# A change to a kernel

A Trainium2 kernel in Tile for eight cores. Each change is traced through the code before it is run; then its result is given, and at the end why.

## The inputs

From the reference program:

~~~python
kernel_name = 'mk_flamingo_gated_d2_seqx_r8_84c07f'
~~~

The reference program's inputs, by name, type and shape, before any split over the cores:

~~~text
x: bfloat16 [8, 256, 128]
ctx_1024: bfloat16 [8, 256, 128]
g_xattn: bfloat16 [2]
g_ffn: bfloat16 [2]
L0_xattn_WK: bfloat16 [128, 128]
L0_xattn_WQ: bfloat16 [128, 128]
L0_xattn_WV: bfloat16 [128, 128]
L0_ffn_clip_x: bfloat16 [1]
L0_ffn_clip_down: bfloat16 [1]
L0_ffn_w_gate: bfloat16 [352, 128]
L0_ffn_w_up: bfloat16 [352, 128]
L0_ffn_w_down: bfloat16 [128, 352]
L1_xattn_Wq: bfloat16 [128, 128]
L1_xattn_bq: bfloat16 [128]
L1_xattn_Wk: bfloat16 [128, 128]
L1_xattn_bk: bfloat16 [128]
L1_xattn_Wv: bfloat16 [128, 128]
L1_xattn_bv: bfloat16 [128]
L1_xattn_We: bfloat16 [128, 128]
L1_xattn_be: bfloat16 [128]
L1_ffn_gate_w: bfloat16 [128, 8]
L1_ffn_gate_b: bfloat16 [8]
L1_ffn_w1: bfloat16 [8, 128, 512]
L1_ffn_b1: bfloat16 [8, 512]
L1_ffn_w2: bfloat16 [8, 512, 128]
L1_ffn_b2: bfloat16 [8, 128]
~~~

## The kernel

This version passes the check below.

~~~python
from contextlib import ExitStack
import concourse.bass as bass
import concourse.bass_isa as bass_isa
from concourse import mybir
A = mybir.AluOpType
F = mybir.ActivationFunctionType
X = mybir.AxisListType.X
f32 = mybir.dt.float32
bf = mybir.dt.bfloat16
f16 = mybir.dt.float16
R16 = 1536.0
LIMIT = 60.0 ** 2 / 160
EXPSET = "natural_log_exp_and_others"
def input_shard_spec():
    b = (("core_a", "core_b", "hbm"), None, None)
    return {"x": b, "ctx_1024": b}
def kernel(tc, ins, outs):
    nc = tc.nc
    out = outs[0]
    P = 128
    D = 128
    V_, S_, T_, G_ = nc.vector, nc.scalar, nc.tensor, nc.gpsimd
    with tc.sbuf_pool(name="c", bufs=1) as cp, tc.psum_pool(name="ps", bufs=1) as pp, tc.manual_schedule(), ExitStack() as late:
        _n = [0]
        def sb(shape, dt=f32, name=None):
            _n[0] += 1
            return cp.tile(shape, dt, name=name or f"s{_n[0]}", tag=f"t{_n[0]}")
        def big(shape, dt=f32):
            _n[0] += 1
            return pp.tile(shape, dt, name=f"b{_n[0]}", tag="big", bufs=2)
        def small(shape, dt=f32):
            _n[0] += 1
            return sp_[0].tile(shape, dt, name=f"m{_n[0]}", tag="small", bufs=len(sp_) + 2)
        wz = sb([P, 512], bf, "wz")
        nc.vector.memset(wz[:], 0.0)
        early = ExitStack()
        sp_ = [early.enter_context(tc.psum_pool(name="ps1", bufs=1))]
        pwarm = sp_[0].tile([P, 512], f32, name="pwarm", tag="warm", bufs=1)
        def warm(*cols):
            for n in cols:
                T_.matmul(pwarm[:, 0:n], lhsT=wz[:, 0:P], rhs=wz[:, 0:n], start=True, stop=True)
        def load(eng, shape, src, dt=bf, name=None):
            t = sb(shape, dt, name)
            eng.dma_start(out=t[:], in_=src)
            return t
        def tr(dst, src, idn):
            T_.transpose(out=dst, in_=src, identity=idn)
        def mm(o, l, r, start=True, stop=True):
            T_.matmul(o, lhsT=l, rhs=r, start=start, stop=stop)
        g1 = sb([P, 8], f32, "g1")
        g2 = sb([P, 8], f32, "g2")
        ev = [sb([P, 8, D], bf, f"ev{t}") for t in range(2)]
        XY = mybir.AxisListType.XY
        sy, sc_ = nc.sync, nc.scalar
        x = load(sy, [P, 2, D], ins["x"][0].rearrange("(t p) d -> p t d", p=P), name="x")
        ctx = load(sc_, [P, 2, D], ins["ctx_1024"][0].rearrange("(t p) d -> p t d", p=P), name="ctx")
        wq = load(sy, [P, D], ins["L0_xattn_WQ"][:, :], name="wq")
        wk = load(sc_, [P, D], ins["L0_xattn_WK"][:, :], name="wk")
        S_.preload_act_table_set(EXPSET)
        cv = sb([P, 6], bf, "cv")
        wg = sb([P, 3, D], bf, "wg")
        wu = sb([P, 3, D], bf, "wu")
        wd = sb([P, 384], bf, "wd")
        V_.memset(wg[96:128, 2, :], 0.0)
        V_.memset(wu[96:128, 2, :], 0.0)
        V_.memset(wd[:, 352:384], 0.0)
        wv = load(sy, [P, D], ins["L0_xattn_WV"][:, :], name="wv")
        def small_load(j):
            k, n, o = (("g_xattn", 2, 0), ("g_ffn", 2, 2), ("L0_ffn_clip_x", 1, 4), ("L0_ffn_clip_down", 1, 5))[j]
            G_.dma_start(out=cv[:, o:o + n], in_=ins[k][:].unsqueeze(0).broadcast_to([P, n]))
        for w, k in ((wg, "L0_ffn_w_gate"), (wu, "L0_ffn_w_up")):
            sy.dma_start(out=w[:, 0:2, :], in_=ins[k][0:256].rearrange("(c p) d -> p c d", p=P))
            sy.dma_start(out=w[0:96, 2, :], in_=ins[k][256:352])
        sy.dma_start(out=wd[:, 0:352], in_=ins["L0_ffn_w_down"][:, :])
        w1 = sb([P, 8, 512], bf, "w1")
        w2 = sb([P, 8, 4, D], bf, "w2")
        def w1_load(hh):
            e = slice(hh * 4, hh * 4 + 4)
            sy.dma_start(out=w1[:, e, :], in_=ins["L1_ffn_w1"][e].rearrange("e d h -> d e h"))
        def w2_load(hh):
            e = slice(hh * 4, hh * 4 + 4)
            sy.dma_start(out=w2[:, e, :, :], in_=ins["L1_ffn_w2"][e].rearrange("e (p c) d -> p e c d", c=4))
        w1_load(0)
        b1 = load(sy, [1, 4096], ins["L1_ffn_b1"][:, :].flatten().unsqueeze(0))
        wk1 = load(sy, [P, D], ins["L1_xattn_Wk"][:, :])
        wq1 = load(sy, [P, D], ins["L1_xattn_Wq"][:, :])
        rows = sb([1, 384], bf, "rows")
        sy.dma_start(out=rows[:, 256:384], in_=ins["L1_xattn_bq"][:].unsqueeze(0))
        bqk = sb([P, 1], bf, "bqk")
        sy.dma_start(out=bqk[:, 0:1], in_=ins["L1_xattn_bq"][:].unsqueeze(1))
        w1_load(1)
        wv1 = load(sy, [P, D], ins["L1_xattn_Wv"][:, :])
        sy.dma_start(out=rows[:, 0:128], in_=ins["L1_xattn_bv"][:].unsqueeze(0))
        w2_load(0)
        w2_load(1)
        we1 = load(sy, [P, D], ins["L1_xattn_We"][:, :])
        sy.dma_start(out=rows[:, 128:256], in_=ins["L1_xattn_be"][:].unsqueeze(0))
        gw = load(sy, [P, 8], ins["L1_ffn_gate_w"][:, :])
        gbb = load(sy, [P, 8], ins["L1_ffn_gate_b"][:].unsqueeze(0).broadcast_to([P, 8]))
        b2 = load(sy, [8, D], ins["L1_ffn_b2"][:, :])
        ident = sb([P, P], bf, "ident")
        identf = sb([P, P], f32, "identf")
        for i in (ident, identf):
            G_.memset(i[:], 0.0)
            G_.affine_select(out=i[:], in_=i[:], pattern=[[-1, P]], compare_op=A.not_equal, fill=1.0, base=0, channel_multiplier=1)
        identh = sb([P, P], f16, "identh")
        V_.tensor_copy(out=identh[:], in_=ident[:])
        small_load(0)
        mask = sb([P, 256], bf, "mask")
        G_.memset(mask[:], 0.0)
        G_.affine_select(out=mask[:, 128:256], in_=mask[:, 128:256], pattern=[[-1, P]], compare_op=A.is_ge, fill=-1e30, base=0, channel_multiplier=1)
        maskT = sb([P, 256], bf, "maskT")
        G_.memset(maskT[:], 0.0)
        G_.affine_select(out=maskT[:, 128:256], in_=maskT[:, 128:256], pattern=[[1, P]], compare_op=A.is_ge, fill=-1e30, base=0, channel_multiplier=-1)
        for j in range(1, 4):
            small_load(j)
        eps = sb([P, 1], f32, "eps")
        V_.memset(eps[:], 1e-5)
        ones = sb([P, P], bf, "ones")
        V_.memset(ones[:], 1.0)
        nhalf = sb([P, 1], f32, "nhalf")
        V_.memset(nhalf[:], -0.5)
        rep = sb([P, 2, 8], f32, "rep")
        V_.memset(rep[:], 3e38)
        posw = sb([1, P], bf, "posw")
        V_.memset(posw[:], 1.0 / 128)
        ve = sb([P, 2, 16, 9], bf, "ve")
        G_.memset(ve[:], 1.0)
        V0 = sb([P, 2, 129], f32, "V0")
        V_.memset(V0[:, :, 128:129], 1.0)
        km = sb([P, 16, 256], bf, "km")
        def km_ones(r, h0):
            G_.tensor_copy(out=km[r:r + 64, h0:h0 + 8, :], in_=ident[r:r + 64, r:r + 8].unsqueeze(2).broadcast_to([64, 8, 256]))
        V_.memset(km[0:64, 0:8, :], 0.0)
        km_ones(64, 0)
        qA = [sb([P, P], bf) for t in range(2)]
        qB = [sb([P, P], bf) for t in range(2)]
        mpad = sb([P, P], bf, "mpad")
        blk = sb([P, 16], bf, "blk")
        V_.tensor_reduce(out=blk[:], in_=ident[:].rearrange("p (h e) -> p h e", h=16), axis=X, op=A.max)
        dumr = sb([P, 1], f32, "dumr")
        G_.partition_all_reduce(dumr[:], nhalf[:], 128, bass_isa.ReduceOp.max)
        cen = sb([P, P], bf, "cen")
        V_.tensor_scalar_add(out=cen[:], in0=ident[:], scalar1=-1.0 / 128)
        def ln_stats(src, mv):
            st = sb([P, 6], f32)
            V_.bn_stats(out=st[:], in_=src)
            V_.bn_aggr(out=mv, in_=st[:])
        def ln_rs(var, rs):
            l = sb([P, 2], f32)
            n = var.shape[1]
            S_.activation(l[:, 0:n], var, F.Ln, bias=eps[:, 0:1])
            S_.activation(rs, l[:, 0:n], F.Exp, scale=-0.5)
        def ln_pool(var, rs):
            l = sb([P, 1], f32)
            G_.tensor_tensor(out=l[:], in0=var, in1=eps[:, 0:1], op=A.add)
            G_.tensor_tensor(out=rs, in0=l[:], in1=nhalf[:, 0:1], op=A.pow)
        def ln_out(dst, src, mv, rs):
            V_.tensor_scalar(out=dst, in0=src, scalar1=mv[:, 0:1], scalar2=rs, op0=A.subtract, op1=A.mult)
        TS = [slice(0, P), slice(P, 256)]
        warm(512, 512, 512, 512, 512, 128)
        pT = small([P, 256], bf)
        for t in range(2):
            tr(pT[:, TS[t]], ctx[:, t, :], ident[:])
        warm(256)
        pW = small([P, P], bf)
        tr(pW[:], wk[:], ident[:])
        mv0 = sb([P, 2, 2], f32, "mv0")
        st = [sb([P, 6], f32) for t in range(2)]
        for t in range(2):
            V_.bn_stats(out=st[t][:], in_=x[:, t, :])
        for t in range(2):
            V_.bn_aggr(out=mv0[:, t, :], in_=st[t][:])
        ctxT = sb([P, 256], bf, "ctxT")
        V_.tensor_copy(out=ctxT[:], in_=pT[:])
        rs0 = sb([P, 2], f32, "rs0")
        ln_rs(mv0[:, :, 1], rs0[:])
        wkT = sb([P, P], f32, "wkT")
        V_.tensor_copy(out=wkT[:], in_=pW[:])
        pQ = small([P, 256])
        mm(pQ[:], wq[:], ctxT[:])
        pV = big([P, 2, D])
        for t in range(2):
            mm(pV[:, t, :], ctxT[:, TS[t]], wv[:])
        ST = big([P, 2, 512])
        mm(ST[:, 0, 0:128], ident[:], maskT[:, 128:256], True, False)
        mm(ST[:, 1, 0:256], ident[:], maskT[:], True, False)
        warm(256)
        xh = [sb([P, D], f32) for t in range(2)]
        for t in range(2):
            ln_out(xh[t][:], x[:, t, :], mv0[:, t, :], rs0[:, t:t + 1])
        QT = sb([P, 256], f32, "QT")
        S_.mul(out=QT[:], in_=pQ[:], mul=1.0 / 128 ** 0.5)
        pX = [small([P, P]), small([P, P])]
        pG = small([P, 256])
        tr(pX[0][:], xh[0][:], identf[:])
        mm(pG[:], wkT[:], QT[:])
        tr(pX[1][:], xh[1][:], identf[:])
        class QW:
            def __init__(self, w):
                self.w = w
                self.am, self.s, self.inv = (sb([P, 3], f32) for _ in range(3))
                self.t16 = [sb([P, D], f16) for _ in range(3)]
                self.wi = [sb([P, D], bf) for _ in range(3)]
            def absmax(self):
                V_.tensor_reduce(out=self.am[:], in_=self.w[:], axis=X, op=A.max, apply_absolute_value=True)
            def scales(self):
                V_.tensor_scalar(out=self.s[:], in0=self.am[:], scalar1=1e-30, scalar2=1.0 / 127, op0=A.max, op1=A.mult)
                V_.reciprocal(out=self.inv[:], in_=self.s[:])
            def round(self):
                for c in range(3):
                    S_.activation(self.t16[c][:], self.w[:, c, :], F.Copy, scale=self.inv[:, c:c + 1], bias=R16)
            def ints(self):
                for c in range(3):
                    V_.tensor_scalar_add(out=self.wi[c][:], in0=self.t16[c][:], scalar1=-R16)
            def turn(self):
                self.pw = small([P, 384], bf)
                for c in range(3):
                    tr(self.pw[:, c * P:(c + 1) * P], self.wi[c][:], ident[:])
        qg, qu = QW(wg), QW(wu)
        qg.absmax()
        xhT = sb([P, 256], f32, "xhT")
        for t in range(2):
            V_.tensor_copy(out=xhT[:, TS[t]], in_=pX[t][:])
        GT = sb([P, 256], f32, "GT")
        S_.copy(out=GT[:], in_=pG[:])
        S = [small([P, 256]) for t in range(2)]
        mm(S[0][:, 0:128], ident[:], mask[:, 128:256], True, False)
        mm(S[1][:], ident[:], mask[:], True, False)
        warm(128)
        mm(S[0][:, 0:128], GT[:, TS[0]], xhT[:, TS[0]], False, True)
        mm(S[1][:], GT[:, TS[1]], xhT[:], False, True)
        mm(ST[:, 0, 0:128], xhT[:, TS[0]], GT[:, TS[0]], False, False)
        mm(ST[:, 1, 0:128], xhT[:, TS[0]], GT[:, TS[1]], False, False)
        mm(ST[:, 1, 128:256], xhT[:, TS[1]], GT[:, TS[1]], False, False)
        ex = sb([P, 6], f32, "ex")
        cr = sb([P, 6], f32, "cr")
        th = sb([P, 4], f32, "th")
        S_.activation(ex[:, 0:4], cv[:, 0:4], F.Exp, scale=2.0)
        V_.tensor_scalar_add(out=cr[:, 0:4], in0=ex[:, 0:4], scalar1=1.0)
        V_.reciprocal(out=cr[:, 0:4], in_=cr[:, 0:4])
        V_.tensor_scalar(out=th[:], in0=cr[:, 0:4], scalar1=-2.0, scalar2=1.0, op0=A.mult, op1=A.add)
        S_.activation(V0[:, :, 0:128], pV[:], F.Copy, scale=th[:, 0:1])
        mx = [sb([P, 1], f32) for t in range(2)]
        PT = [sb([P, (t + 1) * P], f32) for t in range(2)]
        dg = [sb([P, P], bf) for t in range(2)]
        for t in range(2):
            V_.reduce_max(out=mx[t][:], in_=S[t][:, 0:(t + 1) * P], axis=X)
        for t in range(2):
            V_.tensor_scalar(out=dg[t][:], in0=ident[:], scalar1=mx[t][:], scalar2=-1.0, op0=A.mult, op1=A.mult)
        warm(128)
        for t in range(2):
            w = t + 1
            mm(ST[:, t, 0:w * P], ones[:], dg[t][:].unsqueeze(1).broadcast_to([P, w, P]), False, True)
        for t in range(2):
            S_.activation(PT[t][:], ST[:, t, 0:(t + 1) * P], F.Exp)
        w1p = sb([P, 8, 4, P], bf, "w1p")
        def w1mm(e):
            pb = big([P, 2, 512])
            for i in range(2):
                mm(pb[:, i, :], cen[:], w1[:, e + i, :], True, False)
            for i in range(2):
                mm(pb[:, i, :], posw[:], b1[:, (e + i) * 512:(e + i + 1) * 512], False, True)
            return pb
        def w1copy(e, pb):
            S_.copy(out=w1p[:, e:e + 2, :, :], in_=pb[:].rearrange("q e (p c) -> q e c p", c=4))
        pb0 = w1mm(0)
        w1copy(0, pb0)
        qg.scales()
        qu.absmax()
        S_.activation(ex[:, 4:6], cv[:, 4:6], F.Exp, scale=-1.0)
        bqs = sb([1, P], bf, "bqs")
        V_.tensor_scalar_mul(out=bqs[:], in0=rows[:, 256:384], scalar1=1.0 / 32 ** 0.5)
        O = [small([P, 129]) for t in range(2)]
        mm(O[0][:], PT[0][:], V0[:, 0, :])
        mm(O[1][:], PT[1][:, 0:128], V0[:, 0, :], True, False)
        mm(O[1][:], PT[1][:, 128:256], V0[:, 1, :], False, True)
        pb2_ = w1mm(2)
        qg.round()
        qu.scales()
        qu.round()
        dam, dsc, dinv = (sb([P, 1], f32) for _ in range(3))
        V_.tensor_reduce(out=dam[:], in_=wd[:], axis=X, op=A.max, apply_absolute_value=True)
        rr = [sb([P, 1], f32) for t in range(2)]
        x1 = [sb([P, D], f32) for t in range(2)]
        for t in range(2):
            V_.reciprocal(out=rr[t][:], in_=O[t][:, 128:129])
            V_.scalar_tensor_tensor(out=x1[t][:], in0=O[t][:, 0:128], scalar=rr[t][:], in1=x[:, t, :], op0=A.mult, op1=A.add)
        pk = small([P, 256])
        mm(pk[:], wk1[:], ctxT[:])
        pgm = small([P, P])
        mm(pgm[:], wq1[:], wq1[:], True, False)
        mm(pgm[:], bqs[:], bqs[:], False, True)
        pb4 = w1mm(4)
        bqf = sb([P, 1], f32, "bqf")
        kb = sb([P, 256], bf, "kb")
        x1c = sb([P, 2, D], f32, "x1c")
        x1h = [sb([P, D], f32) for t in range(2)]
        mv1 = sb([P, 2, 2], f32, "mv1")
        rs1 = sb([P, 2], f32, "rs1")
        ax = sb([P, 2], f32, "ax")
        ay = sb([P, 2], f32, "ay")
        az = sb([P, 1], f32, "az")
        st = [sb([P, 6], f32) for t in range(2)]
        wgT = sb([P, 384], bf, "wgT")
        wuT = sb([P, 384], bf, "wuT")
        sg = sb([P, 2], f32, "sg")
        thh = sb([P, 1], f32, "thh")
        for t in range(2):
            V_.bn_stats(out=st[t][:], in_=x1[t][:])
        for t in range(2):
            V_.bn_aggr(out=mv1[:, t, :], in_=st[t][:])
        ln_rs(mv1[:, :, 1], rs1[:])
        w1copy(2, pb2_)
        for t in range(2):
            V_.tensor_scalar(out=x1c[:, t, :], in0=x1[t][:], scalar1=mv1[:, t, 0:1], scalar2=None, op0=A.subtract)
        V_.tensor_scalar_add(out=cr[:, 4:6], in0=ex[:, 4:6], scalar1=1.0)
        V_.tensor_reduce(out=ax[:], in_=x1c[:], axis=X, op=A.max, apply_absolute_value=True)
        V_.reciprocal(out=cr[:, 4:6], in_=cr[:, 4:6])
        V_.tensor_mul(out=ay[:], in0=ax[:], in1=rs1[:])
        V_.tensor_scalar_mul(out=sg[:], in0=cr[:, 4:6], scalar1=1.0 / 127)
        V_.tensor_scalar_mul(out=thh[:], in0=th[:, 3:4], scalar1=0.5)
        V_.tensor_scalar(out=az[:], in0=ay[:, 0:1], scalar1=ay[:, 1:2], scalar2=sg[:, 0:1], op0=A.max, op1=A.mult)
        with tc.collective(replica_groups=[list(range(8))], shared_outs=[g1[:], g2[:], ev[0][:], ev[1][:]], sems=4) as cc:
            s_1, s_2, s_3, s_4 = cc.sems
            def gsend(m, dst, sem):
                ma = sb([P, 1], f32)
                G_.partition_all_reduce(ma[:], m, 128, bass_isa.ReduceOp.max)
                cc.remote_dma_broadcast_einops(dst[:], ma[:], remote_sem=sem, repeat="R p c -> S p (R c)")
            def grecv(dst, sem):
                cc.wait_inc(sem, 16, acquire=[dst[:]])
                g = sb([P, 1], f32)
                gi = sb([P, 1], f32)
                V_.reduce_max(out=g[:], in_=dst[:], axis=X)
                V_.reciprocal(out=gi[:], in_=g[:])
                return g, gi
            gsend(az[:], g1, s_1)
            S_.activation(kb[:], pk[:], F.Copy, scale=1.0 / 8 ** 0.5)
            gs, gm, gks, prod = sb([P, P]), sb([P, P], bf), sb([P, 256]), sb([P, 256], bf)
            S_.copy(out=gs[:], in_=pgm[:])
            G_.tensor_tensor(out=gm[:].rearrange("p (h e) -> p h e", h=16), in0=gs[:].rearrange("p (h e) -> p h e", h=16), in1=blk[:].unsqueeze(2).broadcast_to([P, 16, 8]), op=A.mult)
            G_.memset(km[64:128, 8:16, :], 0.0)
            km_ones(0, 8)
            G_.memset(mpad[:], 0.0)
            for t in range(2):
                G_.memset(qA[t][64:128, :], 0.0)
                G_.memset(qB[t][0:64, :], 0.0)
            for hd in range(16):
                r = slice(8 * hd, 8 * hd + 8)
                sy.dma_start(out=km[r, hd, :], in_=kb[r, :])
            for t in range(2):
                V_.tensor_scalar_mul(out=x1h[t][:], in0=x1c[:, t, :], scalar1=rs1[:, t:t + 1])
            pX = small([P, 256])
            for t in range(2):
                tr(pX[:, TS[t]], x1h[t][:], identf[:])
            qg.ints()
            qu.ints()
            qg.turn()
            qu.turn()
            pgk = small([P, 256])
            mm(pgk[:], gm[:], kb[:])
            pb6 = w1mm(6)
            warm(512)
            t16 = sb([P, 384], f16)
            wdq = sb([P, 384], bf)
            V_.tensor_scalar(out=dsc[:], in0=dam[:], scalar1=1e-30, scalar2=1.0 / 127, op0=A.max, op1=A.mult)
            x1T = sb([P, 256], f32, "x1T")
            S_.copy(out=x1T[:], in_=pX[:])
            S_.copy(out=wgT[:], in_=qg.pw[:])
            V_.reciprocal(out=dinv[:], in_=dsc[:])
            V_.tensor_copy(out=wuT[:], in_=qu.pw[:])
            S_.activation(t16[:], wd[:], F.Copy, scale=dinv[:, 0:1], bias=R16)
            S_.copy(out=gks[:], in_=pgk[:])
            G_.tensor_tensor(out=prod[:], in0=gks[:], in1=kb[:], op=A.mult)
            S_.preload_act_table(F.Silu)
            gx, gxi = grecv(g1, s_1)
            xq = sb([P, 256], f16, "xq")
            xqc = sb([P, 256], f16, "xqc")
            xqb = sb([P, 256], bf, "xqb")
            V_.tensor_scalar(out=xq[:], in0=x1T[:], scalar1=gxi[:], scalar2=R16, op0=A.mult, op1=A.add)
            sxg = sb([P, 3], f32, "sxg")
            V_.tensor_scalar_mul(out=sxg[:], in0=qg.s[:], scalar1=gx[:])
            V_.tensor_scalar(out=xqc[:], in0=xq[:], scalar1=R16 + 127, scalar2=R16 - 128, op0=A.min, op1=A.max)
            V_.tensor_scalar_add(out=xqb[:], in0=xqc[:], scalar1=-R16)
            pgu = [small([P, 2, 256]) for c in range(3)]
            for c in range(3):
                cs = slice(c * P, (c + 1) * P)
                mm(pgu[c][:, 0, :], wgT[:, cs], xqb[:])
                mm(pgu[c][:, 1, :], wuT[:, cs], xqb[:])
            sil = [sb([P, 256], f32) for c in range(3)]
            h = [sb([P, 256], f32) for c in range(3)]
            ah = [sb([P, 1], f32) for c in range(5)]
            def hmul(c):
                S_.activation(sil[c][:], pgu[c][:, 0, :], F.Silu, scale=sxg[:, c:c + 1])
                V_.scalar_tensor_tensor(out=h[c][:], in0=pgu[c][:, 1, :], scalar=qu.s[:, c:c + 1], in1=sil[c][:], op0=A.mult, op1=A.mult)
            def hmax(c):
                V_.tensor_reduce(out=ah[c][:], in_=h[c][:], axis=X, op=A.max, apply_absolute_value=True)
            hmul(0)
            hmul(1)
            hmax(0)
            hmul(2)
            hmax(1)
            hmax(2)
            V_.tensor_max(out=ah[3][:], in0=ah[0][:], in1=ah[1][:])
            V_.tensor_scalar(out=ah[4][:], in0=ah[2][:], scalar1=ah[3][:], scalar2=sg[:, 1:2], op0=A.max, op1=A.mult)
            w1copy(4, pb4)
            S_.copy(out=bqf[:, 0:1], in_=bqk[:, 0:1])
            w1copy(6, pb6)
            S_.preload_act_table_set(EXPSET)
            pv = small([P, 2, D])
            for t in range(2):
                mm(pv[:, t, :], ctxT[:, TS[t]], wv1[:], True, False)
                mm(pv[:, t, :], ones[0:1, :], rows[:, 0:128], False, True)
            gsend(ah[4][:], g2, s_2)
            V_.tensor_scalar(out=wdq[:], in0=t16[:], scalar1=-R16, scalar2=dsc[:, 0:1], op0=A.add, op1=A.mult)
            pw = small([P, 384], bf)
            for c in range(3):
                tr(pw[:, c * P:(c + 1) * P], wdq[:, c * P:(c + 1) * P], ident[:])
            pf = small([16, 256])
            mm(pf[:], blk[:], prod[:])
            warm(512, 512, 512)
            wdT = sb([P, 3, D], bf, "wdT")
            S_.copy(out=ve[:, :, :, 0:8], in_=pv[:].rearrange("p t (h e) -> p t h e", h=16))
            V_.tensor_copy(out=wdT[:], in_=pw[:].rearrange("p (c d) -> p c d", c=3))
            gh, ghi = grecv(g2, s_2)
            hq = [sb([P, 256], f16) for c in range(3)]
            hqc = [sb([P, 256], f16) for c in range(3)]
            hqb = [sb([P, 256], bf) for c in range(3)]
            pd = [small([P, D]) for t in range(2)]
            S_.activation(hq[1][:], h[1][:], F.Copy, scale=ghi[:], bias=R16)
            S_.activation(hq[2][:], h[2][:], F.Copy, scale=ghi[:], bias=R16)
            V_.tensor_scalar(out=hq[0][:], in0=h[0][:], scalar1=ghi[:], scalar2=R16, op0=A.mult, op1=A.add)
            so = sb([P, 1], f32, "so")
            def clip(c):
                V_.tensor_scalar(out=hqc[c][:], in0=hq[c][:], scalar1=R16 + 127, scalar2=R16 - 128, op0=A.min, op1=A.max)
            def unbias(c):
                V_.tensor_scalar_add(out=hqb[c][:], in0=hqc[c][:], scalar1=-R16)
            clip(0)
            V_.tensor_scalar(out=so[:], in0=gh[:], scalar1=gx[:], scalar2=th[:, 2:3], op0=A.mult, op1=A.mult)
            unbias(0)
            clip(1)
            clip(2)
            unbias(1)
            unbias(2)
            for c in range(3):
                for t in range(2):
                    mm(pd[t][:], hqb[c][:, TS[t]], wdT[:, c, :], c == 0, c == 2)
                if c < 2:
                    warm(256)
            warm(512, 512)
            fm, f1, safe = sb([16, 1]), sb([1, 1]), sb([1, 1], mybir.dt.int32)
            V_.reduce_max(out=fm[:], in_=pf[:], axis=X)
            x2 = [sb([P, D], f32) for t in range(2)]
            x2h = [sb([P, D], bf) for t in range(2)]
            mv2 = [sb([P, 2], f32) for t in range(2)]
            rs2 = [sb([P, 1], f32) for t in range(2)]
            st = [sb([P, 6], f32) for t in range(2)]
            x2T = [sb([P, P], bf) for t in range(2)]
            for t in range(2):
                V_.scalar_tensor_tensor(out=x2[t][:], in0=pd[t][:], scalar=so[:], in1=x1[t][:], op0=A.mult, op1=A.add)
            for t in range(2):
                V_.bn_stats(out=st[t][:], in_=x2[t][:])
            pf1 = small([1, 16])
            mm(pf1[:], fm[:], identf[0:16, 0:16])
            warm(512, 512, 512)
            for t in range(2):
                V_.bn_aggr(out=mv2[t][:], in_=st[t][:])
                ln_rs(mv2[t][:, 1:2], rs2[t][:])
            V_.reduce_max(out=f1[:], in_=pf1[:], axis=X)
            V_.tensor_scalar(out=safe[:], in0=f1[:], scalar1=LIMIT, scalar2=None, op0=A.is_le)
            ok = nc.values_load(safe[:], engines=(mybir.EngineType.PE, mybir.EngineType.DVE), min_val=0, max_val=1, skip_runtime_bounds_check_because="a comparison gives 0 or 1")
            for t in range(2):
                ln_out(x2h[t][:], x2[t][:], mv2[t][:], rs2[t][:])
            def make_q(t):
                pX = small([P, P], bf)
                tr(pX[:], x2h[t][:], ident[:])
                warm(256)
                V_.tensor_copy(out=x2T[t][:], in_=pX[:])
                pq = small([P, P])
                mm(pq[:], wq1[:], x2T[t][:])
                warm(256)
                V_.tensor_scalar_add(out=qA[t][0:64, :], in0=pq[0:64, :], scalar1=bqf[0:64, 0:1])
                V_.tensor_scalar_add(out=qB[t][64:128, :], in0=pq[64:128, :], scalar1=bqf[64:128, 0:1])
            mxs = sb([P, 16], f32, "mxs")
            def shift(t):
                with tc.If(ok < 1, preferred_fallthrough_block=False):
                    for hp in range(8):
                        ps = small([P, 2, 256])
                        for i in range(2):
                            mm(ps[:, i, :], (qA if hp < 4 else qB)[t][:], km[:, hp * 2 + i, :])
                        V_.reduce_max(out=mxs[:, hp * 2:hp * 2 + 2], in_=ps[:], axis=X)
                    V_.tensor_scalar_mul(out=mpad[:, 64:72], in0=mxs[:, 0:8], scalar1=-1.0)
                    V_.tensor_scalar_mul(out=mpad[:, 0:8], in0=mxs[:, 8:16], scalar1=-1.0)
                    pX = small([P, P], bf)
                    tr(pX[:], mpad[:], ident[:])
                    V_.tensor_copy(out=qA[t][64:72, :], in_=pX[64:72, :])
                    V_.tensor_copy(out=qB[t][0:8, :], in_=pX[0:8, :])
            make_q(0)
            shift(0)
            at = sb([P, 2, D], bf, "at")
            ri = sb([P, 2, 16], f32, "ri")
            def two(shape, dt=f32):
                return [sb(shape, dt) for t in range(2)]
            atT, x3, x3h, x3T1 = two([P, P], bf), two([P, D]), two([P, D], f16), two([P, P], f16)
            mv3, rs3, m8, sgm, msk, nmid, Wt = two([P, 2]), two([P, 1]), two([P, 8]), two([P, 8]), two([P, 8]), two([P, 1]), two([P, 8])
            lg = two([P, 8])
            acc2 = two([P, D])
            WtT, acc, ob = two([8, P], bf), two([P, D]), two([P, D], bf)
            gwp = sb([P, 8], f32, "gwp")
            gwh = sb([P, 2, 8], bf, "gwh")
            def gwprep():
                pb = small([P, 8])
                mm(pb[:], cen[:], gw[:])
                V_.scalar_tensor_tensor(out=gwp[:], in0=gbb[:], scalar=1.0 / 128, in1=pb[:], op0=A.mult, op1=A.add)
                V_.tensor_copy(out=gwh[:, 0, :], in_=gwp[:])
                V_.tensor_sub(out=gwh[:, 1, :], in0=gwp[:], in1=gwh[:, 0, :])
            units = [(t, jp, ip) for t in range(2) for jp in range(2) for ip in range(2)]
            scs, ees, po = {}, {}, {}
            def scores(u):
                t, jp, ip = u
                ts = slice(t * P, (t + 1) * P)
                sc = scs[u] = big([P, 2, 2, 2, P])
                for ii in range(2):
                    for jj in range(2):
                        hd = (ip * 2 + ii) * 4 + jp * 2 + jj
                        for kt in range(2):
                            mm(sc[:, ii, jj, kt, :], km[:, hd, kt * P:(kt + 1) * P], (qA if hd < 8 else qB)[t][:])
                _n[0] += 1
                ee = ees[u] = cp.tile([P, 2, 2, 2, P], bf, name=f"ee{_n[0]}", tag="ee", bufs=3)
                S_.activation(ee[:], sc[:], F.Exp)
            def pv_(u):
                t, jp, ip = u
                if jp == 0 and ip == 0:
                    po[t] = small([P, 16, 9])
                for ii in range(2):
                    for jj in range(2):
                        hd = (ip * 2 + ii) * 4 + jp * 2 + jj
                        for kt in range(2):
                            mm(po[t][:, hd, :], ees[u][:, ii, jj, kt, :], ve[:, kt, hd, :], kt == 0, kt == 1)
            def attn_norm(t):
                if t == 0:
                    V_.reciprocal(out=ri[:, t, :], in_=po[t][:, :, 8])
                V_.tensor_mul(out=at[:, t, :].rearrange("p (h e) -> p h e", h=16), in0=po[t][:, :, 0:8], in1=ri[:, t, :].unsqueeze(2).broadcast_to([P, 16, 8]))
            def attn_turn(t):
                pX = small([P, P], bf)
                tr(pX[:], at[:, t, :], ident[:])
                V_.tensor_copy(out=atT[t][:], in_=pX[:])
            def attn_out(t):
                pe_ = small([P, D])
                mm(pe_[:], ones[0:1, :], rows[:, 128:256], True, False)
                mm(pe_[:], atT[t][:], we1[:], False, True)
                V_.scalar_tensor_tensor(out=x3[t][:], in0=pe_[:], scalar=th[:, 1:2], in1=x2[t][:], op0=A.mult, op1=A.add)
                ln_stats(x3[t][:], mv3[t][:])
                ln_pool(mv3[t][:, 1:2], rs3[t][:])
            def x3_norm(t):
                ln_out(x3h[t][:], x3[t][:], mv3[t][:], rs3[t][:])
            def x3_turn(t):
                pX = small([P, P], f16)
                tr(pX[:], x3h[t][:], identh[:])
                V_.tensor_scalar_add(out=x3T1[t][:], in0=pX[:], scalar1=1.0)
            def gates(t):
                pgt = small([P, 8])
                mm(pgt[:], x3T1[t][:], gwh[:, 0, :], True, False)
                mm(pgt[:], x3T1[t][:], gwh[:, 1, :], False, True)
                V_.tensor_copy(out=lg[t][:], in_=pgt[:])
                yield
                V_.max(out=m8[t][:], in_=lg[t][:])
                V_.tensor_scalar(out=nmid[t][:], in0=m8[t][:, 0:1], scalar1=m8[t][:, 1:2], scalar2=-0.5, op0=A.add, op1=A.mult)
                S_.activation(sgm[t][:], lg[t][:], F.Tanh, bias=nmid[t][:])
                V_.tensor_copy(out=rep[:, t, 0:2], in_=m8[t][:, 0:2])
                V_.match_replace(out=msk[t][:], in_to_replace=rep[:, t, :], in_values=lg[t][:], imm_value=-3e38)
                V_.tensor_scalar(out=msk[t][:], in0=msk[t][:], scalar1=-3e38, scalar2=thh[:, 0:1], op0=A.is_equal, op1=A.mult)
                yield
            def weights(t):
                V_.scalar_tensor_tensor(out=Wt[t][:], in0=sgm[t][:], scalar=1.0, in1=msk[t][:], op0=A.add, op1=A.mult)
            def weights_turn(t):
                pwt = small([8, P])
                tr(pwt[:], Wt[t][:], identf[:])
                V_.tensor_copy(out=WtT[t][:], in_=pwt[:])
            def b2add(t):
                pb2 = small([P, D])
                mm(pb2[:], WtT[t][:], b2[:])
                V_.tensor_add(out=acc2[t][:], in0=pb2[:], in1=acc2[t][:])
            hgs = {}
            def up(t, ep):
                ph = big([P, 2, 4, P])
                for ee in range(2):
                    for c in range(4):
                        mm(ph[:, ee, c, :], w1p[:, ep * 2 + ee, c, :], x3T1[t][:])
                _n[0] += 1
                hg = hgs[t, ep] = cp.tile([P, 2, 4, P], bf, name=f"hg{_n[0]}", tag="hg", bufs=3)
                S_.activation(hg[:], ph[:], F.Gelu)
            def down(t, ep):
                for ee in range(2):
                    py = small([P, D])
                    e = ep * 2 + ee
                    for c in range(4):
                        mm(py[:], hgs[t, ep][:, ee, c, :], w2[:, e, c, :], c == 0, c == 3)
                    if e == 1:
                        V_.tensor_scalar_mul(out=acc2[t][:], in0=py[:], scalar1=Wt[t][:, 1:2])
                        continue
                    a = acc2 if e in (3, 5) else acc
                    V_.scalar_tensor_tensor(out=(ob if e == 7 else a)[t][:], in0=py[:], scalar=Wt[t][:, e:e + 1], in1=(x3 if e == 0 else a)[t][:], op0=A.mult, op1=A.add)
                if ep == 2:
                    V_.tensor_add(out=acc[t][:], in0=acc[t][:], in1=acc2[t][:])
            scores(units[0])
            scores(units[1])
            make_q(1)
            shift(1)
            gwprep()
            for n in range(2, 6):
                scores(units[n])
                pv_(units[n - 2])
            scores(units[6])
            attn_norm(0)
            attn_turn(0)
            pv_(units[4])
            attn_out(0)
            scores(units[7])
            S_.preload_act_table(F.Gelu)
            pv_(units[5])
            warm(512)
            pv_(units[6])
            warm(512)
            pv_(units[7])
            V_.reciprocal(out=ri[:, 1, :], in_=po[1][:, :, 8])
            attn_norm(1)
            attn_turn(1)
            x3_norm(0)
            x3_turn(0)
            gt0, gt1 = gates(0), gates(1)
            next(gt0)
            up(0, 0)
            next(gt0)
            attn_out(1)
            up(0, 1)
            weights(0)
            early.close()
            sp_[:] = [late.enter_context(tc.psum_pool(name="ps2", bufs=1)), None]
            up(0, 2)
            down(0, 0)
            x3_norm(1)
            x3_turn(1)
            up(0, 3)
            next(gt1)
            down(0, 1)
            weights_turn(0)
            b2add(0)
            up(1, 0)
            next(gt1)
            weights(1)
            down(0, 2)
            up(1, 1)
            down(0, 3)
            cc.remote_dma_broadcast_einops(ev[0][:], ob[0][:], remote_sem=s_3, repeat="R p f -> S p R f")
            up(1, 2)
            down(1, 0)
            up(1, 3)
            down(1, 1)
            weights_turn(1)
            b2add(1)
            down(1, 2)
            down(1, 3)
            cc.remote_dma_broadcast_einops(ev[1][:], ob[1][:], remote_sem=s_4, repeat="R p f -> S p R f")
            cc.wait_inc(s_3, 16, acquire=[ev[0][:]])
            nc.sync.dma_start(out=out[:, 0:128, :].rearrange("r p d -> p r d"), in_=ev[0][:])
            cc.wait_inc(s_4, 16, acquire=[ev[1][:]])
        nc.sync.dma_start(out=out[:, 128:256, :].rearrange("r p d -> p r d"), in_=ev[1][:])
~~~

## The check

Each version is built for the chip and then run in the instruction-level simulator with its race detector on. The run must end, and the outputs must be finite and agree with the reference within bounds. A version can fail by a data race, a semaphore race, a deadlock, NaN or inf, wrong values, a read of memory that it has not written, or a refusal by the build. The simulator fills memory that was never written with NaN and refuses most reads of bytes that still belong to an earlier tile. Tile gives a tile its slot at its first write; tiles of one tag take their slots in the order in which the code first writes them, while other ready work may be reordered; a deadlock over slots is found when the kernel is built.

## Change 1, to the kernel above

~~~diff
--- before.py
+++ after.py
@@ -254,6 +254,16 @@
             mm(ST[:, t, 0:w * P], ones[:], dg[t][:].unsqueeze(1).broadcast_to([P, w, P]), False, True)
         for t in range(2):
             S_.activation(PT[t][:], ST[:, t, 0:(t + 1) * P], F.Exp)
+        warm(512)
+        qg.scales()
+        qu.absmax()
+        S_.activation(ex[:, 4:6], cv[:, 4:6], F.Exp, scale=-1.0)
+        bqs = sb([1, P], bf, "bqs")
+        V_.tensor_scalar_mul(out=bqs[:], in0=rows[:, 256:384], scalar1=1.0 / 32 ** 0.5)
+        O = [small([P, 129]) for t in range(2)]
+        mm(O[0][:], PT[0][:], V0[:, 0, :])
+        mm(O[1][:], PT[1][:, 0:128], V0[:, 0, :], True, False)
+        mm(O[1][:], PT[1][:, 128:256], V0[:, 1, :], False, True)
         w1p = sb([P, 8, 4, P], bf, "w1p")
         def w1mm(e):
             pb = big([P, 2, 512])
@@ -264,21 +274,10 @@
             return pb
         def w1copy(e, pb):
             S_.copy(out=w1p[:, e:e + 2, :, :], in_=pb[:].rearrange("q e (p c) -> q e c p", c=4))
-        pb0 = w1mm(0)
-        w1copy(0, pb0)
-        qg.scales()
-        qu.absmax()
-        S_.activation(ex[:, 4:6], cv[:, 4:6], F.Exp, scale=-1.0)
-        bqs = sb([1, P], bf, "bqs")
-        V_.tensor_scalar_mul(out=bqs[:], in0=rows[:, 256:384], scalar1=1.0 / 32 ** 0.5)
-        O = [small([P, 129]) for t in range(2)]
-        mm(O[0][:], PT[0][:], V0[:, 0, :])
-        mm(O[1][:], PT[1][:, 0:128], V0[:, 0, :], True, False)
-        mm(O[1][:], PT[1][:, 128:256], V0[:, 1, :], False, True)
-        pb2_ = w1mm(2)
         qg.round()
         qu.scales()
         qu.round()
+        pb = w1mm(0)
         dam, dsc, dinv = (sb([P, 1], f32) for _ in range(3))
         V_.tensor_reduce(out=dam[:], in_=wd[:], axis=X, op=A.max, apply_absolute_value=True)
         rr = [sb([P, 1], f32) for t in range(2)]
@@ -291,7 +290,6 @@
         pgm = small([P, P])
         mm(pgm[:], wq1[:], wq1[:], True, False)
         mm(pgm[:], bqs[:], bqs[:], False, True)
-        pb4 = w1mm(4)
         bqf = sb([P, 1], f32, "bqf")
         kb = sb([P, 256], bf, "kb")
         x1c = sb([P, 2, D], f32, "x1c")
@@ -311,7 +309,9 @@
         for t in range(2):
             V_.bn_aggr(out=mv1[:, t, :], in_=st[t][:])
         ln_rs(mv1[:, :, 1], rs1[:])
-        w1copy(2, pb2_)
+        w1copy(0, pb)
+        pb = w1mm(2)
+        warm(512)
         for t in range(2):
             V_.tensor_scalar(out=x1c[:, t, :], in0=x1[t][:], scalar1=mv1[:, t, 0:1], scalar2=None, op0=A.subtract)
         V_.tensor_scalar_add(out=cr[:, 4:6], in0=ex[:, 4:6], scalar1=1.0)
@@ -335,19 +335,17 @@
                 V_.reciprocal(out=gi[:], in_=g[:])
                 return g, gi
             gsend(az[:], g1, s_1)
-            S_.activation(kb[:], pk[:], F.Copy, scale=1.0 / 8 ** 0.5)
-            gs, gm, gks, prod = sb([P, P]), sb([P, P], bf), sb([P, 256]), sb([P, 256], bf)
-            S_.copy(out=gs[:], in_=pgm[:])
-            G_.tensor_tensor(out=gm[:].rearrange("p (h e) -> p h e", h=16), in0=gs[:].rearrange("p (h e) -> p h e", h=16), in1=blk[:].unsqueeze(2).broadcast_to([P, 16, 8]), op=A.mult)
             G_.memset(km[64:128, 8:16, :], 0.0)
             km_ones(0, 8)
             G_.memset(mpad[:], 0.0)
             for t in range(2):
                 G_.memset(qA[t][64:128, :], 0.0)
                 G_.memset(qB[t][0:64, :], 0.0)
+            S_.activation(kb[:], pk[:], F.Copy, scale=1.0 / 8 ** 0.5)
             for hd in range(16):
                 r = slice(8 * hd, 8 * hd + 8)
                 sy.dma_start(out=km[r, hd, :], in_=kb[r, :])
+            w1copy(2, pb)
             for t in range(2):
                 V_.tensor_scalar_mul(out=x1h[t][:], in0=x1c[:, t, :], scalar1=rs1[:, t:t + 1])
             pX = small([P, 256])
@@ -355,12 +353,14 @@
                 tr(pX[:, TS[t]], x1h[t][:], identf[:])
             qg.ints()
             qu.ints()
+            gm, prod = sb([P, P], bf), sb([P, 256], bf)
+            V_.tensor_mul(out=gm[:].rearrange("p (h e) -> p h e", h=16), in0=pgm[:].rearrange("p (h e) -> p h e", h=16), in1=blk[:].unsqueeze(2).broadcast_to([P, 16, 8]))
             qg.turn()
             qu.turn()
+            pb4 = w1mm(4)
             pgk = small([P, 256])
             mm(pgk[:], gm[:], kb[:])
-            pb6 = w1mm(6)
-            warm(512)
+            warm(512, 512)
             t16 = sb([P, 384], f16)
             wdq = sb([P, 384], bf)
             V_.tensor_scalar(out=dsc[:], in0=dam[:], scalar1=1e-30, scalar2=1.0 / 127, op0=A.max, op1=A.mult)
@@ -370,8 +370,6 @@
             V_.reciprocal(out=dinv[:], in_=dsc[:])
             V_.tensor_copy(out=wuT[:], in_=qu.pw[:])
             S_.activation(t16[:], wd[:], F.Copy, scale=dinv[:, 0:1], bias=R16)
-            S_.copy(out=gks[:], in_=pgk[:])
-            G_.tensor_tensor(out=prod[:], in0=gks[:], in1=kb[:], op=A.mult)
             S_.preload_act_table(F.Silu)
             gx, gxi = grecv(g1, s_1)
             xq = sb([P, 256], f16, "xq")
@@ -382,6 +380,7 @@
             V_.tensor_scalar_mul(out=sxg[:], in0=qg.s[:], scalar1=gx[:])
             V_.tensor_scalar(out=xqc[:], in0=xq[:], scalar1=R16 + 127, scalar2=R16 - 128, op0=A.min, op1=A.max)
             V_.tensor_scalar_add(out=xqb[:], in0=xqc[:], scalar1=-R16)
+            V_.tensor_mul(out=prod[:], in0=pgk[:], in1=kb[:])
             pgu = [small([P, 2, 256]) for c in range(3)]
             for c in range(3):
                 cs = slice(c * P, (c + 1) * P)
@@ -405,12 +404,12 @@
             V_.tensor_scalar(out=ah[4][:], in0=ah[2][:], scalar1=ah[3][:], scalar2=sg[:, 1:2], op0=A.max, op1=A.mult)
             w1copy(4, pb4)
             S_.copy(out=bqf[:, 0:1], in_=bqk[:, 0:1])
-            w1copy(6, pb6)
             S_.preload_act_table_set(EXPSET)
             pv = small([P, 2, D])
             for t in range(2):
                 mm(pv[:, t, :], ctxT[:, TS[t]], wv1[:], True, False)
                 mm(pv[:, t, :], ones[0:1, :], rows[:, 0:128], False, True)
+            pb6 = w1mm(6)
             gsend(ah[4][:], g2, s_2)
             V_.tensor_scalar(out=wdq[:], in0=t16[:], scalar1=-R16, scalar2=dsc[:, 0:1], op0=A.add, op1=A.mult)
             pw = small([P, 384], bf)
@@ -429,6 +428,7 @@
             pd = [small([P, D]) for t in range(2)]
             S_.activation(hq[1][:], h[1][:], F.Copy, scale=ghi[:], bias=R16)
             S_.activation(hq[2][:], h[2][:], F.Copy, scale=ghi[:], bias=R16)
+            w1copy(6, pb6)
             V_.tensor_scalar(out=hq[0][:], in0=h[0][:], scalar1=ghi[:], scalar2=R16, op0=A.mult, op1=A.add)
             so = sb([P, 1], f32, "so")
             def clip(c):
@@ -605,12 +605,17 @@
                     V_.tensor_add(out=acc[t][:], in0=acc[t][:], in1=acc2[t][:])
             scores(units[0])
             scores(units[1])
+            scores(units[2])
+            pv_(units[0])
             make_q(1)
+            scores(units[3])
+            pv_(units[1])
             shift(1)
             gwprep()
-            for n in range(2, 6):
-                scores(units[n])
-                pv_(units[n - 2])
+            scores(units[4])
+            pv_(units[2])
+            scores(units[5])
+            pv_(units[3])
             scores(units[6])
             attn_norm(0)
             attn_turn(0)
@@ -623,17 +628,18 @@
             pv_(units[6])
             warm(512)
             pv_(units[7])
-            V_.reciprocal(out=ri[:, 1, :], in_=po[1][:, :, 8])
-            attn_norm(1)
-            attn_turn(1)
+            warm(512)
             x3_norm(0)
             x3_turn(0)
+            V_.reciprocal(out=ri[:, 1, :], in_=po[1][:, :, 8])
             gt0, gt1 = gates(0), gates(1)
             next(gt0)
             up(0, 0)
+            attn_norm(1)
+            attn_turn(1)
             next(gt0)
+            up(0, 1)
             attn_out(1)
-            up(0, 1)
             weights(0)
             early.close()
             sp_[:] = [late.enter_context(tc.psum_pool(name="ps2", bufs=1)), None]
~~~

### Trace

1. The hunks in order.
 - After the PT exponentials: `warm(512)` is added, and `qg.scales`, `qu.absmax`, `ex[:, 4:6]`, `bqs` and the O matmuls move above `w1mm`.
 - `pb = w1mm(0)` now follows both `round` calls. Early `w1mm(2)`, `w1mm(4)` and `w1copy(0)` go (tag "big").
 - After `ln_rs`: `w1copy(0, pb)`, `pb = w1mm(2)`, `warm(512)`.
 - Collective head: `gs` and the GpSimd `gm` go, and `kb` moves below the memsets. `w1copy(2, pb)` is added. `gm` becomes a Vector product read from `pgm`.
 - `pb4 = w1mm(4)` comes before `pgk`. `gks` goes, and `prod` is a Vector product from `pgk` placed after `xqb`.
 - `pb6 = w1mm(6)` follows the `pv` matmuls; `w1copy(6, pb6)` follows `hq[2]`.
 - Attention: `scores(2)`, `pv_(0)`, `scores(3)`, `pv_(1)` move before `shift(1)`.
 - Tail: `x3_norm/turn(0)`, `gates` and `up(0, 0)` come before `attn_norm(1)`; `up(0,1)` comes before `attn_out(1)`.

2. Names. `w1p`, `w1mm` and `w1copy` are defined before the first call. `pb` holds w1mm(0) until `w1copy(0, pb)`, is rebound to w1mm(2), and then goes to `w1copy(2, pb)`. The copies cover e = 0, 2, 4, 6, so all 8 experts of `w1p` are written before `up`. No printed line still names `pb0`, `pb2_`, `gs` or `gks`. SBUF loses 512 + 1024 bytes per partition.

3. Tag "big", 2 slots of 2 banks. pV and ST hold both; `V0` releases pV and the PT exponentials release ST, both ahead of w1mm(0). w1mm(0) and w1mm(2) take those slots. w1mm(4) needs `w1copy(0, pb)`, which precedes it on ScalarE and waits only on w1mm(0). w1mm(6) needs `w1copy(2, pb)`, likewise earlier. Scores 0 and 1 need `w1copy(4, pb4)` and `w1copy(6, pb6)`. The latter sits behind `hq[2]`, which waits for `ghi` and the collective, not for any scores matmul. No cycle.

4. Tag "small", `len(sp_) + 2` = 3 slots in ps1. O[0] and O[1] hold two, and pk takes the third. pgm follows `x1[0]`, which frees O[0]. pX uses a freed O slot. `qg.turn` takes pk's slot once `kb` has read it. `qu.turn` takes pgm's slot once the Vector `gm` has read it. Could `gm` wait on `qu.turn`? It follows `qu.ints()` and needs only pgm and blk, so it does not.

5. pgk is then a fourth tile beside pX, qg.pw and qu.pw. Its matmul waits for `S_.copy(out=x1T[:], in_=pX[:])`. ScalarE reaches that after `kb` and `w1copy(2, pb)`, whose matmuls precede pgk on TensorE. The wait ends.

6. pgk now lives until `V_.tensor_mul(out=prod[:], in0=pgk[:], in1=kb[:])`. pgu[0] and pgu[1] use the two pw slots, after `wgT` and `wuT`. pgu[2] waits for `prod`. On VectorE `prod` stands before `hmul(0)`, so it never waits for pgu, and pgk was written long before. Does `pf` see prod? `mm(pf[:], blk[:], prod[:])` comes later in the code and Tile tracks the dependence. pv, pw and pf follow as `hmul` frees the pgu slots; pd[0] and pd[1] take the slots freed by `ve` and `wdT`.

7. Legality of the two products. GpSimd cannot read PSUM, but these run on VectorE. The Trainium skill's PSUM page allows at most one PSUM tensor input per Vector instruction; `blk` and `kb` are in SBUF, so each has one. Outputs are bf16 in SBUF, not PSUM, so the 4-byte write rule is not touched. fp32 copies are dropped without changing the rounded value. pk (ScalarE) and pgm (VectorE) are separate tiles padded to separate banks, so reads at once do not collide.

8. km. GpSimd still issues the memset and `km_ones(0, 8)` before the 16 row DMAs, which read `kb` after its activation in code order. The overlapping writes keep their order.

9. `shift(1)` with po[0] live. po[0] is first written by pv_(0) and last read by `attn_norm(0)` after scores(6). `make_q(1)` uses the other two slots, and VectorE releases both before the If. Inside, ps for hp = 0 and 1 take those two, hp = 2 waits for hp = 0's `reduce_max`, and so on to hp = 7 and then pX. All these waits end inside the block. Is a third slot ever required? Only strict rotation would force ps onto po[0]'s slot; slots come from a free pool, so it does not.

10. Tag "ee", 3 buffers. ee3 needs pv_(0), ee4 pv_(1), ee5 pv_(2), ee6 pv_(3), ee7 pv_(4); each is on TensorE ahead of the matching scores. scores(2) and scores(3) belong to t = 0 and read qA[0]/qB[0], final since `shift(0)`. Units 4 to 7 read t = 1 after `shift(1)`.

11. Accumulation bits in po[0]. Each hd runs kt = 0 with start, then kt = 1 at once, so no group is open when the next start clears the bank's bits. Matmuls in the If write other banks. The values survive, since the PSUM page says only bits are cleared.

12. Tail. po[1] is live while x3_turn's pX and pgt come and go. VectorE reads pX, computes the reciprocal, reads pgt in `lg`, then runs `attn_norm(1)`. At most two other tiles are held. `ri[:, 1, :]` is written before `attn_norm(1)`, which skips its own reciprocal for t = 1. `x3_norm(0)` uses mv3[0] and rs3[0] from `attn_out(0)`. `attn_out(1)` still ends before `early.close()`, and `x3_norm(1)` comes after it. No `warm` runs after the close. The hg tiles before `down(0, 0)` number three, equal to the buffers.

13. Table order on ScalarE is unchanged in kind: Gelu for up(0,0), Tanh, then Gelu. The moved `w1copy` calls are copies. The semaphores s_1 to s_4 keep their sends and waits.

14. Weighing. The riskiest access is the shift(1) block, left with two small slots while po[0] is held; `V_.reduce_max(out=mxs[:, hp * 2:hp * 2 + 2], in_=ps[:], axis=X)` inside the block recycles them. The late pgk read is second, closed by `prod` standing before `hmul(0)`. No fault was found; the forecast is a pass, with slot deadlock as the residual risk.

Verdict before the run: it passes the check (chance of passing: 83 in 100).

### Result

The version deadlocked.

~~~text
concourse.bass_interp.DeadlockException: Deadlock detected!
Tile m257_785 (needed by I-784, BassTileConditionalBlock from kernel.py::486) is waiting for a slot of tag 'small' of pool 'ps1' (bufs=3); only 1 of that tag's slots is held (by m252_747), but this control-flow block can't start until as many are free as its body uses.
If the tiles on a line above must be live at the same time, raise bufs= for their tag or give some of them another tag.
Core 0, ins I-824, InstMatmult from kernel.py::49 deadlocked waiting for instruction I-784, BassTileConditionalBlock from kernel.py::486 to start in instruction I-824
Core 0, ins I-824, InstMatmult from kernel.py::49 deadlocked waiting for instruction I-820, InstMatmult from kernel.py::47 to start in instruction I-824
Core 0, ins I-825, InstTensorScalarPtr from kernel.py::514 deadlocked waiting for instruction I-824, InstMatmult from kernel.py::49 to complete in instruction I-825
Core 0, ins I-825, InstTensorScalarPtr from kernel.py::514 deadlocked waiting for instruction I-784, BassTileConditionalBlock from kernel.py::486 to start in instruction I-825
Core 0, ins I-825, InstTensorScalarPtr from kernel.py::514 deadlocked waiting for instruction I-820, InstMatmult from kernel.py::47 to start in instruction I-825
Core 0, ins I-826, InstTensorCopy from kernel.py::515 deadlocked waiting for instruction I-825, InstTensorScalarPtr from kernel.py::514 to complete in instruction I-826
Core 0, ins I-827, InstTensorTensor from kernel.py::516 deadlocked waiting for instruction I-825, InstTensorScalarPtr from kernel.py::514 to complete in instruction I-827
Core 0, ins I-827, InstTensorTensor from kernel.py::516 deadlocked waiting for instruction I-826, InstTensorCopy from kernel.py::515 to complete in instruction I-827
Core 0, ins I-829, InstMatmult from kernel.py::49 deadlocked waiting for instruction I-821, InstTensorCopy from kernel.py::496 to complete in instruction I-829
[cut]
~~~

## Trying a fix

The printed part of the message (its end is cut) says that block I-784, line 486, the `tc.If` of `shift`, cannot start for m257_785. The counter identifies it: `pv_(units[0])` makes po[0] as m252, `make_q(1)` makes m253 and m254, `scores(units[3])` takes 255 and 256, so m257 is the first `ps` of `shift(1)`. Its body fills all three small slots, and all must be free before it starts. m252_747 is freed by `attn_norm(0)`, behind the block. The change's `pv_(units[0])` above `shift(1)` set this off; I-824 and I-825 in `gwprep` only follow. No pv_ may precede the block. The banks are full (4 big, 3 small, 1 warm), so reordering is the cure. `scores(units[3])` follows `pv_(units[0])`, which frees its ee buffer; `scores(units[2])` can stay early.

~~~diff
--- before.py
+++ after.py
@@ -607,10 +607,10 @@
             scores(units[1])
             scores(units[2])
+            make_q(1)
+            shift(1)
+            gwprep()
             pv_(units[0])
-            make_q(1)
             scores(units[3])
             pv_(units[1])
-            shift(1)
-            gwprep()
             scores(units[4])
             pv_(units[2])
~~~

At `shift(1)` only the two `make_q(1)` tiles precede it in tag small, and VectorE releases both, so three slots come free. Units 0 to 2 hold exactly the three ee buffers; `pv_(units[0])` frees one for unit 3. Big slots are freed by exponentials that need nothing after the block. The residual risk is a fault in the reordered tail, hidden so far, where po[1] leaves two small slots and each other tile is read promptly. A pass is likely. Chance of passing: 88 in 100.

The patched version passed the check.

The run confirms that moving `pv_(units[0])` behind `shift(1)` cures the deadlock, for the check, not on a chip. The early `scores(units[3])` and both early `pv_` calls are given up; `scores(units[2])` stays early.

"No pv_ may precede the block" holds only while `po[0]` and the block's body share tag small and the body needs all of that tag's slots. "only the two `make_q(1)` tiles precede it" overlooks finished tiles such as `pf1`. Unit 3's exponential does need `pv_(units[0])`, after the block.

## Why change 1 failed

The deciding rule is in the message: a conditional block "can't start until as many are free as its body uses". Eight `ps` and one `pX` under a tag of three buffers demand all three slots, and two free ones did not suffice. `attn_norm(0)` also needs `pv_(units[2])` and `pv_(units[3])`, both written after `shift(1)`. In the passing kernel `shift(1)` preceded every `pv_`, so po[0] held no slot then.

On a chip. The build stops while the instructions are being ordered, so no program exists and nothing reaches a chip.

On a chip. The build stops while the instructions are being ordered, so no program exists and nothing reaches a chip.

The trace in hindsight. Step 9 went wrong. It found po[0] live across `shift(1)` and counted two remaining slots, then let `ps` recycle them inside the block: "All these waits end inside the block." That treats the block's tiles like straight-line code. Its closing argument, "slots come from a free pool, so it does not", answers rotation only, not admission of the block.

A Tile `If` is scheduled as one discrete unit, which should have raised the question of what must be free before it starts. The printed code gives the count: bufs is `len(sp_) + 2` = 3, and the body writes nine "small" tiles.

Step 10 has the buffer order right, and the patched version keeps it: `pv_(units[0])` still precedes `scores(units[3])`. Step 14 named the right place but kept it as a residual risk. The byte count in step 2 is right.

To carry over. When a change moves work ahead of a Tile `If` block, list the tiles still held when the block starts and check that each tag used in its body has as many free slots as the body needs. Recycling inside the body does not lower that demand to what happens to be free.
